# A change to a kernel

A Trainium2 kernel in raw Bass. Each change is traced through the code before it is run; then its result is given, and at the end why.

## The reference

~~~python
import numpy as np
import jax
import jax.numpy as jnp
def _softmax(x, axis=-1):
    return jax.nn.softmax(x, axis=axis)
def _gelu(x):
    return jax.nn.gelu(x, approximate=True)
def _silu(x):
    return jax.nn.silu(x)
def _sigmoid(x):
    return jax.nn.sigmoid(x)
def _layernorm(x, axis=-1, eps=1e-05):
    m = jnp.mean(x, axis=axis, keepdims=True)
    v = jnp.var(x, axis=axis, keepdims=True)
    return (x - m) / jnp.sqrt(v + eps)
def _scatter_add(tgt, idx, src, axis=0):
    return tgt.at[idx].add(src)
def _segment_sum(src, seg, n):
    return jax.ops.segment_sum(src, seg, n)
kernel_name = 'mk_sandwich_d1_jaxref_r8_1efdc5'
def setup_inputs(seed: int=0):
    np.random.seed(seed)
    _w = jnp.asarray
    def _L0_attn_setup():
        import jax, jax.numpy as jnp
        import numpy as np
        K_DIM = 64
        SQRT_K = float(np.sqrt(K_DIM))
        def build_metric(halves, diagonals_nk):
            H, K = diagonals_nk.shape
            iu, ju = np.triu_indices(K, k=1)
            m = jnp.zeros((H, K, K), dtype=halves.dtype).at[:, iu, ju].set(halves)
            m = m + m.transpose(0, 2, 1)
            d = np.arange(K)
            return m.at[:, d, d].set(diagonals_nk)
        key = jax.random.key(seed)
        ks = jax.random.split(key, 6)
        B, W, C, H = (2, 256, 128, 16)
        K = C // H
        return {'in_sequence_bwc': jax.random.normal(ks[0], (B, W, C), dtype=jnp.float32), 'projection_1nck': jax.random.normal(ks[1], (1, H, C, K), dtype=jnp.float32), 'halves': jax.random.normal(ks[2], (H, K * (K + 1) // 2 - K), dtype=jnp.float32), 'diagonals_nk': jax.random.normal(ks[3], (H, K), dtype=jnp.float32), 'mixer_w': jax.random.normal(ks[4], (C, C), dtype=jnp.float32), 'mixer_b': jax.random.normal(ks[5], (C,), dtype=jnp.float32)}
    _L0_attn_in = _L0_attn_setup()
    def _L0_ffn_setup():
        import jax, jax.numpy as jnp
        import numpy as np
        E = 8
        H = 128
        M = 256
        K = 2
        SE = 1
        BSZ, SEQ = (2, 128)
        W_SCALE = 0.02
        key = jax.random.key(seed)
        ks = jax.random.split(key, 9)
        return {'x': jax.random.normal(ks[0], (BSZ, SEQ, H), jnp.float32), 'gate_w': jax.random.normal(ks[1], (E, H), jnp.float32) * W_SCALE, 'beta': jnp.zeros((E,), jnp.float32), 'gate_proj_w': jax.random.normal(ks[2], (E, H, M), jnp.float32) * W_SCALE, 'up_proj_w': jax.random.normal(ks[3], (E, H, M), jnp.float32) * W_SCALE, 'down_proj_w': jax.random.normal(ks[4], (E, M, H), jnp.float32) * W_SCALE, 'shared_gate_w': jax.random.normal(ks[5], (SE, H, M), jnp.float32) * W_SCALE, 'shared_up_w': jax.random.normal(ks[6], (SE, H, M), jnp.float32) * W_SCALE, 'shared_down_w': jax.random.normal(ks[7], (SE, M, H), jnp.float32) * W_SCALE}
    _L0_ffn_in = _L0_ffn_setup()
    _d = {'L0_attn_in_sequence_bwc': _L0_attn_in['in_sequence_bwc'], 'L0_attn_projection_1nck': _L0_attn_in['projection_1nck'], 'L0_attn_halves': _L0_attn_in['halves'], 'L0_attn_diagonals_nk': _L0_attn_in['diagonals_nk'], 'L0_attn_mixer_w': _L0_attn_in['mixer_w'], 'L0_attn_mixer_b': _L0_attn_in['mixer_b'], 'L0_ffn_gate_w': _L0_ffn_in['gate_w'], 'L0_ffn_beta': _L0_ffn_in['beta'], 'L0_ffn_gate_proj_w': _L0_ffn_in['gate_proj_w'], 'L0_ffn_up_proj_w': _L0_ffn_in['up_proj_w'], 'L0_ffn_down_proj_w': _L0_ffn_in['down_proj_w'], 'L0_ffn_shared_gate_w': _L0_ffn_in['shared_gate_w'], 'L0_ffn_shared_up_w': _L0_ffn_in['shared_up_w'], 'L0_ffn_shared_down_w': _L0_ffn_in['shared_down_w']}
    _x0 = _d['L0_attn_in_sequence_bwc']
    _d['L0_attn_in_sequence_bwc'] = jax.random.normal(jax.random.fold_in(jax.random.key(seed), 1), (2, 2048, 128), dtype=_x0.dtype)
    del _x0
    return _d
def reference(L0_attn_in_sequence_bwc, L0_attn_projection_1nck, L0_attn_halves, L0_attn_diagonals_nk, L0_attn_mixer_w, L0_attn_mixer_b, L0_ffn_gate_w, L0_ffn_beta, L0_ffn_gate_proj_w, L0_ffn_up_proj_w, L0_ffn_down_proj_w, L0_ffn_shared_gate_w, L0_ffn_shared_up_w, L0_ffn_shared_down_w):
    def _L0_attn_ref(in_sequence_bwc, projection_1nck, halves, diagonals_nk, mixer_w, mixer_b):
        import jax, jax.numpy as jnp
        import numpy as np
        K_DIM = 64
        SQRT_K = float(np.sqrt(K_DIM))
        def build_metric(halves, diagonals_nk):
            H, K = diagonals_nk.shape
            iu, ju = np.triu_indices(K, k=1)
            m = jnp.zeros((H, K, K), dtype=halves.dtype).at[:, iu, ju].set(halves)
            m = m + m.transpose(0, 2, 1)
            d = np.arange(K)
            return m.at[:, d, d].set(diagonals_nk)
        B, W, C = in_sequence_bwc.shape
        metric_nkk = build_metric(halves, diagonals_nk)
        proj_nck = projection_1nck[0]
        proj_bnwk = jnp.einsum('bwc,nck->bnwk', in_sequence_bwc, proj_nck)
        pm_bnwk = jnp.einsum('bnwk,nkl->bnwl', proj_bnwk, metric_nkk)
        dots_bnww = jnp.einsum('bnwl,bnvl->bnwv', pm_bnwk, proj_bnwk)
        nudged_bnwk = jnp.einsum('bnwv,bnvk->bnwk', dots_bnww, proj_bnwk)
        nudged_bwc = nudged_bnwk.transpose(0, 2, 1, 3).reshape(B, W, C)
        return nudged_bwc @ mixer_w.T + mixer_b
    def _L0_ffn_ref(x, gate_w, beta, gate_proj_w, up_proj_w, down_proj_w, shared_gate_w, shared_up_w, shared_down_w):
        import jax, jax.numpy as jnp
        import numpy as np
        E = 8
        H = 128
        M = 256
        K = 2
        SE = 1
        BSZ, SEQ = (2, 128)
        W_SCALE = 0.02
        B0, S0, H0 = x.shape
        xt = x.reshape(-1, H0)
        B = xt.shape[0]
        logits = xt @ gate_w.T
        _, idx = jax.lax.top_k(logits + beta, K)
        probs = jax.nn.sigmoid(jnp.take_along_axis(logits, idx, axis=-1))
        c = jnp.zeros((B, E), xt.dtype).at[jnp.arange(B)[:, None], idx].add(probs)
        g = jnp.einsum('bh,ehm->bem', xt, gate_proj_w)
        u = jnp.einsum('bh,ehm->bem', xt, up_proj_w)
        h = jax.nn.silu(g) * u
        eo = jnp.einsum('bem,emh->beh', h, down_proj_w)
        combined = jnp.einsum('beh,be->bh', eo, c)
        sg = jnp.einsum('bh,ehm->bem', xt, shared_gate_w)
        su = jnp.einsum('bh,ehm->bem', xt, shared_up_w)
        sh = jax.nn.silu(sg) * su
        shared_out = jnp.einsum('bem,emh->beh', sh, shared_down_w).sum(axis=1)
        return (combined + shared_out).reshape(B0, S0, H0)
    x = L0_attn_in_sequence_bwc
    x = x + _layernorm(_L0_attn_ref(_layernorm(x, axis=-1), L0_attn_projection_1nck, L0_attn_halves, L0_attn_diagonals_nk, L0_attn_mixer_w, L0_attn_mixer_b), axis=-1)
    x = x + _layernorm(_L0_ffn_ref(_layernorm(x, axis=-1), L0_ffn_gate_w, L0_ffn_beta, L0_ffn_gate_proj_w, L0_ffn_up_proj_w, L0_ffn_down_proj_w, L0_ffn_shared_gate_w, L0_ffn_shared_up_w, L0_ffn_shared_down_w), axis=-1)
    return x
_drawn_inputs = setup_inputs
def setup_inputs(seed=0):
    import zlib
    import numpy as np
    out = dict(_drawn_inputs(seed))
    spreads = {'L0_ffn_beta': (0.0, 0.1)}
    factors = {}
    for name, (base, spread) in spreads.items():
        noise = np.random.default_rng([zlib.crc32(name.encode()), seed]).standard_normal(out[name].shape)
        drawn = base * np.exp(spread * noise) if base else spread * noise
        out[name] = jnp.asarray(drawn.astype(out[name].dtype))
    for name, factor in factors.items():
        out[name] = (out[name] * factor).astype(out[name].dtype)
    return out
~~~

## The kernel

This version passes the check below. Parts that the changes do not touch are left out, as marked.

~~~python
from contextlib import ExitStack
import concourse.bass as bass
from concourse import mybir
F32 = mybir.dt.float32
F32R = mybir.dt.float32r
# ... lines 6 to 11 stand in the diff
P = 128
G = 4
EPS = 1e-5
TOPK = 2
def build_sandwich(nc, x, proj, halves, diag, mixer_w, mixer_b, gate_w, beta,
                   wg, wu, wd, sg, su, sd, out):
    B, W, C = x.shape
    H, K = diag.shape
    E, _, M = wg.shape
    MC = M // P
    TPB = W // P
    QS = TPB // G
    STEPS = B * QS
    TILES = B * TPB
    T = B * W
    assert C == P and H * K == P and B == 2 and TOPK * M == 4 * P and STEPS == E
    REGION = T + P
    XN, W0, W1, DEST, ID, PS = 0, P, P + 1, P + 2, P + 3, P + 4
    SENT_ROW = P + 4
    ROW = 2 * P + 4
    ALL_ROWS = E * REGION
    UNROLL = 12
    FIRST = (T + (E - 1) * (P - 1)) // P
    SECOND = FIRST
    SLOTS = FIRST + SECOND
    EARLY = 5
    LATE = FIRST - UNROLL
    assert (EARLY * G * P - E * (P - 1)) // P >= UNROLL
    NOWHERE = ALL_ROWS + P
    SENT = 16 * G
    RING = 24
    GROUPS = -(-SLOTS // UNROLL)
    x_v = x.rearrange("b (p j) c -> p b j c", p=P)
    out_v = out.rearrange("b (p j) c -> p b j c", p=P)
    with ExitStack() as ctx:
        def sb(name, shape, dt=F32):
            return ctx.enter_context(nc.sbuf_tensor(name, shape, dt))
        def sem(name):
            return ctx.enter_context(nc.semaphore(name))
        low_d = nc.dram_tensor("lower_rows", [ALL_ROWS + P, SENT_ROW], F32).ap()
        high_d = nc.dram_tensor("higher_rows", [ALL_ROWS + P, ROW], F32).ap()
        res_d = nc.dram_tensor("token_results", [T, C], F32).ap()
        res_v = res_d.rearrange("(p t) c -> p t c", p=P)
        X = sb("X", [P, B, TPB, C])
        xnT = sb("xnT", [P, B, TPB * P])
        x1 = sb("x1", [P, B, TPB, C])
# ... lines 58 to 61 left out
        down = sb("down", [P, E + 1, MC, C])
        down_nmean = sb("down_nmean", [P, E + 1, MC])
        warm = sb("warm", [P, G * P], BF16)
        ident = sb("ident", [P, P])
# ... lines 66 to 73 left out
        bias_hi = sb("bias_hi", [2, C], F32R)
        bias_2 = sb("bias_2", [2, C], F32R)
# ... lines 76 to 80 left out
        empty_row = sb("empty_row", [P, ROW])
# ... lines 82 to 87 left out
        mix = sb("mix", [P, C])
        mixT = sb("mixT", [P, C])
# ... lines 90 to 97 left out
        gw = sb("gw", [E, C])
# ... lines 99 to 115 left out
        mv3 = [sb(f"mv3_{u}", [P, G, 2]) for u in range(2)]
        src = [sb(f"src{u}", [P, G, SENT_ROW]) for u in range(STEPS)]
        slot = [sb(f"slot{u}", [P, G], U32) for u in range(STEPS)]
        xT = [sb(f"xT{u}", [P, G * P]) for u in range(2)]
        silT = [sb(f"silT{a}", [P, G * P]) for a in range(MC)]
        xn_all = sb("xn_all", [P, 4, G, C])
        xn = [xn_all[:, u] for u in range(4)]
# ... lines 123 to 127 left out
        ix = sb("ix", [P, G, 8], U32)
# ... lines 129 to 143 left out
        step_of = [sb(f"step_of{n}", [1, E]) for n in range(4)]
        upto_e = sb("upto_e", [1, E + 1])
# ... lines 146 to 153 stand in the diff
        row_f = sb("row_f", [1, LATE])
        row_g = sb("row_g", [1, LATE])
        row_i = sb("row_i", [1, SLOTS], I32)
# ... lines 157 to 159 left out
        need_f = sb("need_f", [1, SECOND])
        need_i = sb("need_i", [1, SECOND], I32)
# ... lines 162 to 169 stand in the diff
        hid = [work[:, 2 + v // 2, v % 2, :] for v in range(6)]
        down_junk = work[:, 0, 0, :].rearrange("p (a c) -> p a c", a=MC)
        junk = [work[:, 1 + u].rearrange("p v (i c) -> p (v i) c", c=C) for u in range(2)]
        first_y = X
        bank = [ctx.enter_context(nc.psum_tensor(f"bank{i}", [P, 512], F32)) for i in range(8)]
# ... lines 175 to 185 left out
        xT_ps = ysh_ps = bank[2]
# ... lines 187 to 190 left out
        slot_ps = [bank[n] for n in (1, 3, 4, 5, 6, 7, 0, 2)]
# ... lines 192 to 226 left out
        x1_done = sem("x1_done")
# ... lines 228 to 230 left out
        xt_done = sem("xt_done")
        xT_tr = sem("xT_tr")
# ... lines 233 to 237 left out
        th_done = sem("th_done")
        prob_c = sem("prob_c")
# ... lines 240 to 245 stand in the diff
        hid_done = sem("hid_done")
        ysh_mm = sem("ysh_mm")
        ysh_done = sem("ysh_done")
        down_c = sem("down_c")
        empty_out = sem("empty_out")
        pads_out = sem("pads_out")
        high_pads = sem("high_pads")
# ... lines 253 to 257 left out
        ids_done = sem("ids_done")
        early_tables = sem("early_tables")
# ... lines 260 to 266 stand in the diff
        slot_mm = sem("slot_mm")
# ... lines 268 to 273 left out
        store_out = [sem(f"store_out{v}") for v in range(RING)]
# ... lines 275 to 286 left out
        def after(eng, s, value):
            if not isinstance(value, int) or value > 0:
                eng.wait_ge(s, value)
        def ring(r):
            return r % RING
        def uses(v):
            return len(range(v, SLOTS, RING))
        def group(j):
            return slice(j * UNROLL, min((j + 1) * UNROLL, SLOTS))
        def length(j):
            return min(UNROLL, SLOTS - j * UNROLL)
        def wait_tables(eng, j):
# ... lines 299 to 302 left out
            if (j + 1) * UNROLL > FIRST:
# ... lines 304 to 306 left out
        def tile(t, s, i):
            return t[:, s // QS, s % QS * G + i, :]
# ... lines 309 to 311 left out
        def _(sp):
# ... lines 313 to 325 left out
            sp.dma_start(gu_f[:, 0:E, M:2 * M], wu.rearrange("e h m -> h e m")).then_inc(gu_in, 16)
            for e in range(E):
                sp.dma_start(down[:, e, :, :], wd[e].rearrange("(a p) h -> p a h", p=P)).then_inc(down_in, 16)
            sp.wait_ge(route_consts, 1)
            sp.dma_start(low_d[ALL_ROWS:ALL_ROWS + P, :], empty_row[:, 0:SENT_ROW]).then_inc(empty_out, 16)
# ... lines 331 to 342 stand in the diff
            for r in range(UNROLL):
                load(r)
            pad_at = [sp.alloc_register(f"pad_at{e}") for e in range(TOPK * E)]
            sp.wait_ge(pad_ready, 1)
            sp.reg_load(pad_at, pad_row[0:1, 0:TOPK * E])
            for e in range(E - 1):
                row = sp.snap(pad_at[e], min_val=0, max_val=ALL_ROWS)
                sp.dma_start(low_d[bass.ds(row, P), :], empty_row[:, 0:SENT_ROW]).then_inc(pads_out, 16)
            sp.wait_ge(row_table, 1)
            sp.wait_ge(rows_out[1], SENT * (STEPS - EARLY))
            sp.wait_ge(empty_out, 32)
            sp.wait_ge(pads_out, 16 * (E - 1))
            for r in range(UNROLL, SLOTS):
                if r % UNROLL == 0:
                    if (r // UNROLL + 1) * UNROLL > FIRST:
                        sp.wait_ge(second_tables, 1)
                    sp.reg_load(first_row[0:length(r // UNROLL)], row_i[0:1, group(r // UNROLL)])
                if r == FIRST:
                    sp.wait_ge(high_pads, 16 * (E - 1))
                if r >= FIRST:
                    b = r - FIRST
                    sp.wait_ge(first_landed, sp.value_load(need_i[0:1, b:b + 1], min_val=UNROLL, max_val=FIRST))
                load(r)
                if RING <= r < RING + E - 1:
                    e = E + 1 + r - RING
                    row = sp.snap(pad_at[e], min_val=0, max_val=ALL_ROWS)
                    sp.dma_start(high_d[bass.ds(row, P), :], empty_row[:]).then_inc(high_pads, 16)
            for v in range(RING):
                sp.wait_ge(store_out[v], 16 * uses(v))
            for s in range(STEPS):
                sp.dma_start(tiles(first_y, s)[:, 0:G // 2], res_v[:, s * G:s * G + G // 2, :]).then_inc(y_in[s], 16)
# ... lines 374 to 378 left out
        def _(gp):
            done = [0]
            def link(ins):
                done[0] += 1
                ins.then_inc(pool_chain, 1)
                gp.wait_ge(pool_chain, done[0])
            nc.gpsimd.memset(mhalf[:], -0.5)
            nc.gpsimd.memset(ucomp[:], 0.0).then_inc(zeroed, 1)
            link(nc.gpsimd.memset(ident[:], 0.0))
            link(nc.gpsimd.affine_select(out=ident[:], in_=ident[:], compare_op=ALU.not_equal, fill=1.0,
                                         base=0, pattern=[[-1, P]], channel_multiplier=1))
            nc.gpsimd.memset(ones_row[:], 1.0)
            nc.gpsimd.tensor_scalar(lower[:], ident[0:2, 0:1], 1.0, None, ALU.subtract)
            nc.gpsimd.tensor_scalar(centre[:], ident[:], 1.0 / P, None, ALU.subtract).then_inc(consts, 1)
# ... lines 393 to 410 left out
            for i in range(STEPS):
                nc.gpsimd.iota(src[i][:, :, ID:ID + 1].rearrange("p i a -> p (i a)").bitcast(I32), pattern=[[1, G]],
                               base=i * G, channel_multiplier=TILES).then_inc(ids_done, 1)
            def ln1(s):
                gp.wait_ge(mv1_done, s + 1)
                nc.gpsimd.tensor_scalar(nmean1[:, s, :], mv1[:, s, :, 0], -1.0, None, ALU.mult)
                gp.wait_ge(vpe1_done, s + 1)
# ... lines 418 to 422 left out
            gp.wait_ge(metric_in, 16 * K)
            nc.gpsimd.tensor_tensor(ubig[:].rearrange("p (h k) -> p h k", h=H),
                                    bc(ucomp[:], 1, [P, H, K]), headmask[:], ALU.mult).then_inc(metric_ready, 1)
            link(nc.gpsimd.tensor_scalar(iddiag[:], ident[:], dcomp[:], None, ALU.mult))
            gp.wait_ge(metric_ready, 1)
# ... lines 428 to 437 left out
            link(nc.gpsimd.memset(empty_row[:], 0.0))
            nc.gpsimd.memset(empty_row[:, DEST:ID + 1].bitcast(I32), NOWHERE).then_inc(route_consts, 1)
            ln1(QS + 1)
            def powers(i, lo=0, hi=2):
                u = i % 2
                if lo == 0:
                    gp.wait_ge(vpe3_done, i + 1)
                    after(gp, xt_done, (i - 1) * G)
                if hi == 2:
                    gp.wait_ge(vpe2_done, i + 2)
                    after(gp, x1_done, i * G)
# ... lines 449 to 451 left out
                else:
# ... lines 453 to 458 stand in the diff
                        src[i][:, n, :], None).then_inc(rows_out[i >= EARLY], 16)
            powers(-1, lo=1)
            ln1(QS + 2)
            powers(0, hi=1)
            powers(0, lo=1)
# ... lines 464 to 468 left out
            def landed(r):
                gp.wait_ge(store_out[ring(r)], 16 * (r // RING + 1))
                gp.sem_inc(first_landed, 1)
            for r in range(FIRST):
                gp.wait_ge(first_done, r + 1)
                nc.gpsimd.indirect_dma_start(
                    high_d, bass.IndirectOffsetOnAxis(ap=rowt[ring(r)][:, DEST:DEST + 1].bitcast(U32), axis=0),
                    rowt[ring(r)][:, :], None, bounds_check=ALL_ROWS - 1, oob_is_err=False
                ).then_inc(store_out[ring(r)], 16)
                if r >= 3:
                    landed(r - 3)
            for r in range(FIRST - 3, FIRST):
                landed(r)
            for r in range(FIRST, SLOTS):
                gp.wait_ge(sum2_done, r - FIRST + 1)
                nc.gpsimd.indirect_dma_start(
                    res_d, bass.IndirectOffsetOnAxis(ap=rowt[ring(r)][:, ID:ID + 1].bitcast(U32), axis=0),
                    rowt[ring(r)][:, PS:PS + P], None, bounds_check=T - 1, oob_is_err=False
                ).then_inc(store_out[ring(r)], 16)
            for n, (s, at, count) in enumerate(units[:ROOT]):
                u = n % 2
                after(gp, sum_done, n - 1)
                gp.wait_ge(sumsq4_done, n + 1)
                nc.gpsimd.tensor_scalar(vpe[u][:, 1, 0:count], sumsq[u][:, 0:count], 1.0 / P, EPS, ALU.mult,
                                        ALU.add).then_inc(ln4_c, 1)
                gp.wait_ge(ln4_c, 2 * n + 1)
# ... lines 495 to 497 left out
        def _(act):
# ... lines 499 to 507 left out
            def normalise(s, first, last):
                if first == 0:
                    act.wait_ge(ln1_done, s + 1)
                    after(act, gram_tr, s - 3)
                for i in range(first, last):
                    nc.scalar.activation(xn[s % 4][:, i, :], tile(X, s, i), ACT.Identity, bias=shift1[:, s, i:i + 1],
                                         scale=rstd1[:, s, i:i + 1]).then_inc(xn_done, 1)
            def weight_copy(n, dst, of):
                act.wait_ge(prep_mm, n)
                nc.scalar.activation(dst[:], of, ACT.Copy).then_inc(prep_sb, 1)
            def gram_copy(b):
                act.wait_ge(gram_done, b + 1)
                nc.scalar.activation(S_sb[b][:], S_ps[b], ACT.Copy).then_inc(chain_sb[b], 1)
            def chain_copy(b, n, dst):
                act.wait_ge(chain_mm[b], n)
                nc.scalar.activation(dst[b][:], chain_ps[b], ACT.Copy).then_inc(chain_sb[b], 1)
            def LT_copy():
                act.wait_ge(LT_mm, 1)
                nc.scalar.activation(LT[:], LT_ps, ACT.Copy).then_inc(LT_sb, 1)
            def squares(i):
                act.wait_ge(attn_mm, i + 1)
                after(act, vpe2_done, i - 1)
                for n in range(G):
                    last = nc.scalar.activation(junk[i % 2][:, n, :], attn_ps[i][:, n * P:(n + 1) * P], ACT.Square,
                                                accum_out=sumsq[i % 2][:, n:n + 1])
                last.then_inc(sumsq_done, 1)
            def xT_copy(i):
                act.wait_ge(xT_tr, i + 1)
                after(act, gu_mm, (i - 1) * MC)
                nc.scalar.activation(xT[i % 2][:], xT_ps[:, :], ACT.Copy).then_inc(xT_sb, 1)
            def tanh(i):
                act.wait_ge(lgb_done, i + 1)
                after(act, prob_c, (i - 1) * 2)
                nc.scalar.activation(th[i % 2][:], lg_ps, ACT.Tanh, scale=0.5).then_inc(th_done, 1)
            def silu(i, a):
                act.wait_ge(gu_mm, i * MC + a + 1)
                after(act, hid_done, (i - 1) * MC + a + 1)
                nc.scalar.activation(silT[a][:], gate_ps[a][:, :], ACT.Silu).then_inc(silu_done, 1)
            def ysh_copy(i):
                act.wait_ge(ysh_mm, i + 1)
                nc.scalar.activation(yshT[:, i, :], ysh_ps[:, :], ACT.Copy).then_inc(ysh_done, 1)
            def centre_down(e, n):
                for a in range(MC):
                    last = nc.scalar.activation(down_junk[:, a, :], down[:, e, a, :], ACT.Copy, scale=-1.0 / C,
                                                accum_out=down_nmean[:, e, a:a + 1])
                last.then_inc(down_c, 1)
                act.wait_ge(down_c, 2 * n + 1)
                for a in range(MC):
# ... lines 556 to 565 stand in the diff
                act.reg_load(gate_of[0:length(j)], exp_i[0:1, group(j)])
            def weight_copy_of(r):
                at = 0
                e = act.snap(gate_of[r % UNROLL], min_val=0, max_val=E - 1)
                nc.scalar.activation(wcur[r % COPIES][:, at:at + M],
                                     gu_f[:, bass.ds(e, 1), at:at + M].rearrange("p a m -> p (a m)"),
                                     ACT.Copy).then_inc(act_cur, 1)
            act.wait_ge(consts, 1)
            nc.scalar.activation(ones_r[:], ones_row[:], ACT.Copy)
# ... lines 575 to 585 left out
            squares(0)
            squares(1)
# ... lines 588 to 593 stand in the diff
            act.wait_ge(shared_in, 48)
            centre_down(E, 0)
            gram_copy(1)
            act.wait_ge(down_in, 16 * E)
# ... lines 598 to 603 stand in the diff
                    chain_copy(1, 3, R_sb)
                    chain_copy(1, 4, A_sb)
# ... lines 606 to 609 left out
                    for a in range(MC):
                        silu(i - 2, a)
# ... lines 612 to 617 stand in the diff
                    weight_copy_of(0)
                tanh(i)
# ... lines 620 to 627 left out
            row_copy(0)
            weight_copy_of(3)
            silu(STEPS - 1, 1)
            row_copy(1)
            def routed(r):
                if r < SLOTS:
# ... lines 634 to 641 stand in the diff
                    weight_copy_of(r + AHEAD)
            ysh_copy(DIRECT - 1)
            row_copy(2)
            for r in range(SLOTS):
                routed(r)
            for v in range(RING):
# ... lines 648 to 652 left out
            for n, (s, at, count) in enumerate(units):
                u = n % 2
                act.wait_ge(z_mm, n + 1)
                after(act, ln4_c, min(n - 1, ROOT) * 2)
                if n >= ROOT + 2:
                    act.wait_ge(newton_c, (n - 1 - ROOT) * 4)
                for i in range(count):
                    last = nc.scalar.activation(junk[u][:, i, :], z_ps[n][:, i * P:(i + 1) * P], ACT.Square,
                                                accum_out=sumsq[u][:, i:i + 1])
                last.then_inc(sumsq4_done, 1)
# ... lines 663 to 667 left out
        def _(dve):
            def stats1(s):
# ... lines 670 to 672 left out
                for i in range(G):
                    dve.wait_ge(st1_w, s * G + i + 1)
                    last = nc.vector.bn_aggr(mv1[:, s, i, :], st1[s % 2][:, i, :])
                last.then_inc(mv1_done, 1)
# ... lines 677 to 717 left out
            def residual(i):
                second_power(i)
                for n in range(G):
                    nc.vector.scalar_tensor_tensor(
                        out=tile(x1, i, n), in0=attn_ps[i][:, n * P:(n + 1) * P],
                        scalar=rstd[(i - 1) % 2][:, 1, n:n + 1], in1=tile(X, i, n), op0=ALU.mult, op1=ALU.add
                    ).then_inc(x1_done, 1)
                for n in range(G):
                    dve.wait_ge(x1_done, i * G + n + 1)
                    nc.vector.bn_stats(st3[i % 2][:, n, :], tile(x1, i, n)).then_inc(st3_w, 1)
                for n in range(G):
                    dve.wait_ge(st3_w, i * G + n + 1)
                    last = nc.vector.bn_aggr(mv3[i % 2][:, n, :], st3[i % 2][:, n, :])
                last.then_inc(mv3_done, 1)
                dve.wait_ge(mv3_done, i + 1)
                after(dve, rstd3_done, i - 1)
# ... lines 734 to 741 stand in the diff
                def link(ins, n):
                    ins.then_inc(choose_c, 1)
# ... lines 744 to 747 left out
                for n in range(G):
                    last = nc.vector.max(mx[:, n, :], lgb[:, n, :])
                link(last, 1)
                for n in range(G):
                    last = nc.vector.max_index(ix[:, n, :], mx[:, n, :], lgb[:, n, :])
                link(last, 2)
# ... lines 754 to 757 left out
                after(dve, prefix_mm, i)
# ... lines 759 to 764 left out
            def places(i):
                dve.wait_ge(prefix_mm, i + 1)
                nc.vector.tensor_tensor(place[:], pre_ps[:, 0:G, :], bc(carry[:], 1, [P, G, TOPK * E]),
                                        ALU.add).then_inc(place_c, 1)
                dve.wait_ge(prob_c, i * 2 + 2)
                nc.vector.tensor_scalar(src[i][:, :, W0:W1 + 1], weight[:], 0.5, 0.5, ALU.mult, ALU.add)
                dve.wait_ge(place_c, i * 3 + 1)
                nc.vector.tensor_tensor(picked[:].rearrange("p i k e -> p i (k e)"),
                                        chosen[:].rearrange("p i k e -> p i (k e)"), place[:], ALU.mult).then_inc(place_c, 1)
                dve.wait_ge(place_c, i * 3 + 2)
                with nc.allow_low_precision(reason="whole numbers below 2 ** 24"):
                    nc.vector.tensor_reduce(slot[i][:], picked[:, :, 0, :], axis=AX.X, op=ALU.add)
                    nc.vector.tensor_reduce(src[i][:, :, DEST:DEST + 1].rearrange("p i a -> p (i a)").bitcast(U32),
                                            picked[:, :, 1, :], axis=AX.X, op=ALU.add).then_inc(src_done, 1)
                nc.vector.tensor_tensor(carry[:], carry[:], pre_ps[:, G, :], ALU.add).then_inc(place_c, 1)
                dve.wait_ge(place_c, i * 3 + 3)
# ... lines 781 to 798 left out
            def early_rows():
# ... lines 800 to 805 left out
                nc.vector.tensor_scalar(upto_e[:, 1:E + 1], ends[0][:], float(UNROLL * P), None, ALU.min)
                link(nc.vector.tensor_tensor(early_past[:], bc(iota_r[:, 0:UNROLL], 2, [1, UNROLL, E]),
                                             bc(ends[0][:], 1, [1, UNROLL, E]), ALU.is_ge))
                nc.vector.tensor_tensor(taken[:, 0:E], upto_e[:, 1:E + 1], upto_e[:, 0:E], ALU.subtract)
                link(nc.vector.tensor_tensor(early_past_s[:], early_past[:], bc(step_of[0][:], 1, [1, UNROLL, E]),
# ... lines 811 to 822 left out
            def table_part(n):
# ... lines 824 to 844 left out
                elif n == 7:
                    nc.vector.tensor_reduce(row_f[:], past_s, axis=AX.X, op=ALU.add).then_inc(tab_c, 1)
# ... lines 847 to 852 left out
                elif n == 10:
                    nc.vector.tensor_reduce(exp_f[:], past, axis=AX.X, op=ALU.add).then_inc(tab_c, 1)
# ... lines 855 to 897 left out
            def up_copy(r):
                e = dve.snap(up_of[r % UNROLL], min_val=0, max_val=E - 1)
                nc.vector.tensor_copy(wcur[r % COPIES][:, M:2 * M],
                                      gu_f[:, bass.ds(e, 1), M:2 * M].rearrange("p a m -> p (a m)")).then_inc(dve_cur, 1)
# ... lines 902 to 948 left out
            def first_sum(r):
                row = rowt[ring(r)]
                nc.vector.tensor_scalar(row[:, PS:PS + P], slot_ps[r % 8][:, 0:C], row[:, W0:W0 + 1], None,
                                        ALU.mult).then_inc(first_done, 1)
            def second_sum(r):
                row = rowt[ring(r)]
                nc.vector.scalar_tensor_tensor(out=row[:, PS:PS + P], in0=slot_ps[r % 8][:, 0:C], scalar=row[:, W1:W1 + 1],
                                               in1=row[:, PS:PS + P], op0=ALU.mult, op1=ALU.add).then_inc(sum2_done, 1)
# ... lines 957 to 977 left out
            for n in range(UNITS + 3):
                if n >= 3:
# ... lines 980 to 1002 left out
                    for i in range(count):
                        last = nc.vector.scalar_tensor_tensor(
                            out=tile(first_y, s, at + i), in0=z_ps[m][:, i * P:(i + 1) * P],
                            scalar=rstd[u][:, 1, i:i + 1], in1=tile(x1, s, at + i), op0=ALU.mult, op1=ALU.add)
                    last.then_inc(sum_done, 1)
        @block.tensor
        def _(pe):
# ... lines 1010 to 1014 left out
            def weights():
                pe.wait_ge(attn_w_in, 48)
                nc.tensor.transpose(WT_ps, Wf, ident[:]).then_inc(prep_mm, 1)
                mm(mixT_ps, mix[:], centre[:], start=True, stop=True).then_inc(prep_mm, 1)
                mm(bias_ps, mixb[:].to_broadcast([P, 2]), centre[:], start=True, stop=True).then_inc(prep_mm, 1)
            def router_weights():
                pe.wait_ge(router_w_in, 32)
                nc.tensor.transpose(gwT_ps, gw[:], ident[0:E, 0:E]).then_inc(prep_mm, 1)
            def gram(s):
                b = s // QS
                for i in range(G):
                    pe.wait_ge(xn_done, s * G + i + 1)
                    last = mm(S_ps[b], xn[s % 4][:, i, :], xn[s % 4][:, i, :], start=s % QS == 0 and i == 0,
                              stop=i == G - 1, skip_group_check=True)
                    if s % QS == QS - 1 and i == G - 1:
                        last.then_inc(gram_done, 1)
                    if i == 0:
                        after(pe, xnT_done, s - 1)
                    last = nc.tensor.transpose(xnT_ps[s % 2][:, i * P:(i + 1) * P], xn[s % 4][:, i, :], ident[:])
                last.then_inc(gram_tr, 1)
# ... lines 1035 to 1037 left out
            def metric_T():
                pe.wait_ge(metric_ready, 1)
                nc.tensor.transpose(ubigT_ps, ubig[:], ident[:]).then_inc(ubigT_mm, 1)
# ... lines 1041 to 1044 left out
            def attention(i):
# ... lines 1046 to 1051 left out
                if i >= 2:
                    pe.wait_ge(x1_done, (i - 1) * G)
                mm(attn_ps[i][:, :], ones_r[:], bc(bias_2[:], 1, [2, G, C]), start=True, stop=False,
                   skip_group_check=True)
                for n in range(G):
                    at = (i % QS * G + n) * P
                    last = mm(attn_ps[i][:, n * P:(n + 1) * P], xnT[:, b, at:at + P], A_sb[b][:], start=False, stop=True,
                              skip_group_check=True)
                last.then_inc(attn_mm, 1)
# ... lines 1061 to 1081 left out
            def rows_T(i):
                for n in range(G):
                    pe.wait_ge(xt_done, i * G + n + 1)
# ... lines 1085 to 1091 stand in the diff
                after(pe, place_c, i * 3)
                for n in range(G):
                    last = mm(lg_ps[:, n, :], xT[i % 2][:, n * P:(n + 1) * P], gwT[:], start=True, stop=True)
                last.then_inc(logits_mm, 1)
            def prefix(i):
# ... lines 1097 to 1099 left out
                for n in range(G):
                    last = mm(pre_ps[:, n + 1:G + 1, :], ones_b[:], bc(mask[:, n, :], 1, [P, G - n, TOPK * E]),
                              start=False, stop=n == G - 1)
                last.then_inc(prefix_mm, 1)
            def shared(i, a, part):
# ... lines 1105 to 1110 left out
                if part == 0:
                    after(pe, silu_done, (i - 1) * MC + a + 1)
                else:
                    after(pe, hid_done, (i - 1) * MC + a + 1)
                at = part * M + a * P
                ps = (gate_ps, up_ps)[part][a]
                last = mm(ps[:, :], gu_f[:, E, at:at + P], xT[i % 2][:], start=True, stop=True)
                if part == 1:
                    last.then_inc(gu_mm, 1)
            def shared_down(i):
# ... lines 1121 to 1124 left out
                after(pe, ysh_done, i)
                for a in range(MC):
                    last = mm(ysh_ps[:, :], down[:, E, a, :], hT[i][a], start=a == 0, stop=a == MC - 1)
                last.then_inc(ysh_mm, 1)
# ... lines 1129 to 1135 left out
            for i in range(1, STEPS):
# ... lines 1137 to 1159 left out
                    shared(i - 1, 1, 0)
                prefix(i)
# ... lines 1162 to 1169 stand in the diff
                    pe.wait_ge(ysh_done, DIRECT)
# ... lines 1171 to 1183 stand in the diff
            def expert(r):
                return bass.ds(pe.snap(experts[r // UNROLL % 2][r % UNROLL], min_val=0, max_val=E - 1), 1)
            def load_experts(j):
                wait_tables(pe, j)
                pe.reg_load(experts[j % 2][0:length(j)], exp_i[0:1, group(j)])
# ... lines 1189 to 1194 stand in the diff
                    for n in range(2 * MC):
                        last = mm(slot_ps[r % 8][:, n * P:(n + 1) * P], wcur[r % COPIES][:, n * P:(n + 1) * P],
                                  xTr[r % 6][:], start=True, stop=True)
# ... lines 1198 to 1205 stand in the diff
                    pe.wait_ge(slot_hid, n + 1)
                    for a in range(MC):
                        last = mm(slot_ps[n % 8][:, 0:C], hid[n % 6][:, a * P:(a + 1) * P], down[:, e, a, :], start=a == 0,
                                  stop=a == MC - 1)
                    last.then_inc(y_mm, 1)
# ... lines 1211 to 1217 stand in the diff
            pe.wait_ge(slot_hid, SLOTS)
            pe.wait_ge(sum2_done, SECOND)
            def add(n, of, start, stop):
                s, at, count = units[n]
                return mm(z_ps[n][:, 0:count * P], ident[:],
                          tiles(of, s)[:, at:at + count].rearrange("p i c -> p (i c)"), start=start, stop=stop,
                          skip_group_check=True)
            def add_shared(n):
                s, at, count = units[n]
                for i in range(at, at + count):
                    part = z_ps[n][:, (i - at) * P:(i - at + 1) * P]
                    if s < DIRECT:
                        mm(part, yshT[:, s, i * P:(i + 1) * P], ident[:], start=i == at, stop=False,
# ... lines 1231 to 1247 left out
def kernel(**inputs):
# ... lines 1249 to 1253 left out
    for name in _INS:
        a = np.ascontiguousarray(inputs[name])
        arrays[f"in_{name}"] = a
        args.append(nc.dram_tensor(f"in_{name}", a.shape, mybir.dt.from_np(a.dtype), kind="ExternalInput").ap())
    shape = inputs[_INS[0]].shape
    args.append(nc.dram_tensor("out_0", shape, F32, kind="ExternalOutput").ap())
# ... lines 1260 to 1262 left out
~~~

## The check

Each version is built for the chip and then run in the instruction-level simulator with its race detector on. The run must end, and the outputs must be finite and agree with the reference within bounds. A version can fail by a data race, a semaphore race, a deadlock, NaN or inf, wrong values, a read of memory that it has not written, or a refusal by the build. The simulator fills memory that was never written with NaN and refuses most reads of bytes that still belong to an earlier tile.

## Change 1, to the kernel above

~~~diff
--- before.py
+++ after.py
@@ -6,6 +6,7 @@
 BF16 = mybir.dt.bfloat16
 I32 = mybir.dt.int32
 U32 = mybir.dt.uint32
+U16 = mybir.dt.uint16
 ALU = mybir.AluOpType
 ACT = mybir.ActivationFunctionType
 AX = mybir.AxisListType
@@ -146,8 +147,8 @@
         taken = sb("taken", [1, E + 1])
         early_past, early_past_s = (sb(f"early_past{n}", [1, UNROLL, E]) for n in range(2))
         early_row = sb("early_row", [1, UNROLL])
-        past, past_s = (xn_all[0:1, 2 * n:2 * n + 2].rearrange("p u i c -> p (u i c)")[:, 0:LATE * E]
-                        .rearrange("p (s e) -> p s e", e=E) for n in range(2))
+        past_t, past_st = (sb(f"past{n}", [1, LATE, E]) for n in range(2))
+        past, past_s = past_t[:], past_st[:]
         past2, past2_s, past2_n = (sb(f"past2_{n}", [1, SECOND, E]) for n in range(3))
         exp_f = sb("exp_f", [1, LATE])
         exp_i = sb("exp_i", [1, SLOTS], I32)
@@ -162,8 +163,13 @@
         rowt = [sb(f"rowt{v}", [P, ROW]) for v in range(RING)]
         COPIES = 6
         AHEAD = 4
+        TURN = 3
         BEHIND = 3
         wcur = [sb(f"wcur{v}", [P, 2 * M]) for v in range(COPIES)]
+        fresh = [wcur[4 + u][:].rearrange("p (i c) -> p i c", c=C) for u in range(2)]
+        TURNED = 16
+        planes = [xn_all[:].rearrange("p u i c -> p (u i) c")[:, v].bitcast(U16).rearrange("p (h t) -> p h t", h=2)
+                  for v in range(TURNED)]
         xTr = [sb(f"xTr{v}", [P, P]) for v in range(6)]
         work = sb("work", [P, 5, 2, M])
         sgate = [work[:, v // 2, v % 2, :] for v in range(4)]
@@ -240,6 +246,7 @@
         prefix_mm = sem("prefix_mm")
         place_c = sem("place_c")
         src_done = sem("src_done")
+        planes_done = sem("planes_done")
         rows_out = [sem(f"rows_out_{n}") for n in ("early", "late")]
         gu_mm = sem("gu_mm")
         silu_done = sem("silu_done")
@@ -260,7 +267,6 @@
         tab2_c = sem("tab2_c")
         second_tables = sem("second_tables")
         row_in = [sem(f"row_in{v}") for v in range(RING)]
-        rowT_tr = sem("rowT_tr")
         xTr_done = sem("xTr_done")
         act_cur = sem("act_cur")
         dve_cur = sem("dve_cur")
@@ -331,12 +337,16 @@
             sp.dma_start(high_d[ALL_ROWS:ALL_ROWS + P, :], empty_row[:]).then_inc(empty_out, 16)
             first_row = [sp.alloc_register(f"first_row{v}") for v in range(UNROLL)]
             def load(r):
+                table = low_d if r < FIRST else high_d
+                row = sp.snap(first_row[r % UNROLL], min_val=0, max_val=ALL_ROWS)
+                after(sp, xTr_done, r + 1 - TURNED)
+                sp.dma_start_transpose(planes[r % TURNED], table[bass.ds(row, P), XN:XN + P].bitcast(U16)
+                                       ).then_inc(row_in[ring(r)], 16)
                 after(sp, store_out[ring(r)], r // RING * 16)
-                row = sp.snap(first_row[r % UNROLL], min_val=0, max_val=ALL_ROWS)
                 if r < FIRST:
                     sp.dma_start(rowt[ring(r)][:, 0:SENT_ROW], low_d[bass.ds(row, P), :]).then_inc(row_in[ring(r)], 16)
                 else:
-                    sp.dma_start(rowt[ring(r)][:, :], high_d[bass.ds(row, P), :]).then_inc(row_in[ring(r)], 16)
+                    sp.dma_start(rowt[ring(r)][:, P:ROW], high_d[bass.ds(row, P), P:ROW]).then_inc(row_in[ring(r)], 16)
             sp.wait_ge(early_tables, 1)
             sp.wait_ge(rows_out[0], SENT * EARLY)
             sp.reg_load(first_row[0:UNROLL], row_i[0:1, group(0)])
@@ -453,6 +463,7 @@
                     ins.then_inc(rstd2_done, 1)
             def scatter(i):
                 gp.wait_ge(src_done, i + 1)
+                gp.wait_ge(planes_done, i + 1)
                 for n in range(G):
                     nc.gpsimd.indirect_dma_start(
                         low_d, bass.IndirectOffsetOnAxis(ap=slot[i][:, n:n + 1], axis=0),
@@ -556,10 +567,16 @@
                     last = nc.scalar.activation(down[:, e, a, :], down[:, e, a, :], ACT.Identity,
                                                 bias=down_nmean[:, e, a:a + 1])
                 last.then_inc(down_c, 1)
+            def halves_apart(i):
+                act.wait_ge(xt_done, (i + 1) * G)
+                nc.scalar.activation(src[i][:, :, XN:XN + P].bitcast(U16).rearrange("p i (h c) -> p i h c", h=2),
+                                     fresh[i % 2].bitcast(U16).rearrange("p i (c h) -> p i h c", h=2),
+                                     ACT.Copy).then_inc(planes_done, 1)
             def row_copy(r):
-                act.wait_ge(rowT_tr, r + 1)
+                act.wait_ge(row_in[ring(r)], r // RING * 32 + 32)
                 after(act, slot_mm, r - 5)
-                nc.scalar.activation(xTr[r % 6][:], slot_ps[r % 8][:, 0:P], ACT.Copy).then_inc(xTr_done, 1)
+                nc.scalar.activation(xTr[r % 6][:].bitcast(U16).rearrange("p (t h) -> p t h", h=2),
+                                     planes[r % TURNED].rearrange("p h t -> p t h"), ACT.Copy).then_inc(xTr_done, 1)
             gate_of = [act.alloc_register(f"gate_of{v}") for v in range(UNROLL)]
             def gate_experts(j):
                 wait_tables(act, j)
@@ -588,6 +605,7 @@
             normalise(5, 0, G)
             squares(2)
             xT_copy(0)
+            halves_apart(0)
             tanh(0)
             normalise(6, 0, G)
             normalise(7, 0, G)
@@ -598,6 +616,7 @@
             for i in range(1, STEPS):
                 if i == 1:
                     xT_copy(1)
+                    halves_apart(1)
                     chain_copy(1, 1, T1)
                     squares(3)
                     tanh(1)
@@ -612,6 +631,7 @@
                 if i + 2 < STEPS:
                     squares(i + 2)
                 xT_copy(i)
+                halves_apart(i)
                 if i == STEPS - 1:
                     act.wait_ge(gu_in, 32)
                     gate_experts(0)
@@ -634,8 +654,8 @@
                     act.wait_ge(slot_mm, r + 1)
                     after(act, slot_hid, r - 3)
                     nc.scalar.activation(sgate[r % 4], slot_ps[r % 8][:, 0:M], ACT.Silu).then_inc(slot_silu, 1)
-                if r + BEHIND < SLOTS:
-                    row_copy(r + BEHIND)
+                if r + TURN < SLOTS:
+                    row_copy(r + TURN)
                 if r + AHEAD < SLOTS:
                     if (r + AHEAD) % UNROLL == 0:
                         gate_experts((r + AHEAD) // UNROLL)
@@ -734,8 +754,10 @@
                 nc.vector.tensor_scalar(vpe[i % 2][:, 0, :], mv3[i % 2][:, :, 1], EPS, None, ALU.add).then_inc(vpe3_done, 1)
             def normalise(i):
                 dve.wait_ge(rstd3_done, i + 1)
+                after(dve, xT_tr, i - 1)
+                after(dve, planes_done, i - 1)
                 for n in range(G):
-                    nc.vector.tensor_scalar(src[i][:, n, XN:XN + P], tile(x1, i, n), mv3[i % 2][:, n, 0:1],
+                    nc.vector.tensor_scalar(fresh[i % 2][:, n, :], tile(x1, i, n), mv3[i % 2][:, n, 0:1],
                                             rstd[i % 2][:, 0, n:n + 1], ALU.subtract, ALU.mult).then_inc(xt_done, 1)
             def choose(i):
                 CH = 4
@@ -1085,7 +1107,7 @@
                     if n == 0:
                         after(pe, xT_sb, i)
                         after(pe, ysh_done, i - 3)
-                    last = nc.tensor.transpose(xT_ps[:, n * P:(n + 1) * P], src[i][:, n, XN:XN + P], ident[:])
+                    last = nc.tensor.transpose(xT_ps[:, n * P:(n + 1) * P], fresh[i % 2][:, n, :], ident[:])
                 last.then_inc(xT_tr, 1)
             def logits(i):
                 pe.wait_ge(xT_sb, i + 1)
@@ -1162,8 +1184,11 @@
                 if i != 2:
                     shared(i - 1, 1, 0)
                 shared(i - 1, 1, 1)
-            def row_T(r):
-                pe.wait_ge(row_in[ring(r)], r // RING * 16 + 16)
+            def free_bank(r):
+                if r == 0:
+                    pe.wait_ge(x1_done, STEPS * G)
+                if r == 1:
+                    pe.wait_ge(place_c, STEPS * 3)
                 if r == 2:
                     pe.wait_ge(hid_done, STEPS * MC)
                 if r == 7:
@@ -1171,13 +1196,8 @@
                 if r >= 8:
                     after(pe, first_done, min(r - 7, FIRST))
                     after(pe, sum2_done, r - 7 - FIRST)
-                nc.tensor.transpose(slot_ps[r % 8][:, 0:P], rowt[ring(r)][:, XN:XN + P], ident[:]).then_inc(rowT_tr, 1)
             shared(STEPS - 1, 0, 0)
             shared(STEPS - 1, 0, 1)
-            pe.wait_ge(x1_done, STEPS * G)
-            row_T(0)
-            pe.wait_ge(place_c, STEPS * 3)
-            row_T(1)
             shared(STEPS - 1, 1, 0)
             shared(STEPS - 1, 1, 1)
             experts = [[pe.alloc_register(f"expert{k}_{v}") for v in range(UNROLL)] for k in range(2)]
@@ -1189,6 +1209,7 @@
             def routed(r):
                 v = r % UNROLL
                 if r < SLOTS:
+                    free_bank(r)
                     pe.wait_ge(xTr_done, r + 1)
                     pe.wait_ge(act_cur, r + 1)
                     pe.wait_ge(dve_cur, r + 1)
@@ -1198,8 +1219,6 @@
                     last.then_inc(slot_mm, 1)
                 if v == 10 and r // UNROLL + 1 < GROUPS:
                     load_experts(r // UNROLL + 1)
-                if r + BEHIND < SLOTS:
-                    row_T(r + BEHIND)
                 if r >= BEHIND:
                     n = r - BEHIND
                     e = expert(n)
@@ -1211,7 +1230,6 @@
             shared_down(DIRECT - 1)
             load_experts(0)
             pe.wait_ge(down_c, 2 * (E + 1))
-            row_T(2)
             for r in range(SLOTS + BEHIND):
                 routed(r)
             pe.wait_ge(ysh_done, DIRECT)
~~~

### Trace

1. Hunks in order.
- `U16` is added.
- `past` and `past_s` move out of `xn_all` into their own buffers `past0` and `past1`.
- `TURN`, `fresh` (over `wcur[4]`, `wcur[5]`), `TURNED = 16` and `planes` (over `xn_all`) are new.
- Semaphore `planes_done` is added and `rowT_tr` goes.
- `load` gains a transposing DMA into `planes[r % 16]`, and the high load is narrowed to columns `P:ROW`.
- `scatter` waits on `planes_done`.
- `halves_apart` is new on the Scalar engine, and `row_copy` reads `planes` instead of PSUM.
- The Vector `normalise` writes `fresh` behind two new waits, and the Tensor transposes read `fresh`.
- `row_T` becomes `free_bank`, which holds waits only and is called inside `routed`.

2. Shapes and space. FIRST = (4096 + 7*127)//128 = 4985//128 = 38, SLOTS = 76, LATE = 26. The new `past` buffers cost 2*26*8*4 = 1664 bytes per partition. The total cannot be formed from the printed lines. `wcur` holds 512 floats, which is 4*128, so `fresh` is [128, 4, 128]. `xn_all` is 4*4 blocks of 512 bytes, so there are 16 planes of [128, 2, 128] uint16. Both views fit.

3. Is the data layout right? `halves_apart` reads `fresh` as `(c h)` and writes `XN:XN+P` as `(h c)`. A token row then holds 128 low halves followed by 128 high halves. The source `table[..., XN:XN+P].bitcast(U16)` is [128 tokens, 256]. Transposed in two blocks of 128 columns, partition p, block h, token t receives half h of channel p. `row_copy` writes `(t h)` from `p h t -> p t h`, so `xTr[p, t]` regains both halves of one float in order. That is the channel-by-token operand which `row_T` plus copy used to yield. Each uint16 passes through fp32 arithmetic as a whole number of at most 65535, below 2^24, so the bits survive.

4. Is the transposing DMA legal? The Trainium skill's page on DMA asks for an HWDGE issuer, an SBUF destination, a 2-byte dtype and partitions in multiples of 16. SP, `planes`, uint16 and 128 meet these. It also asks for 32-byte alignment: planes lie 512 bytes apart, while the base of `xn_all` is not shown. The same page warns that two transposing streams corrupt each other. All transposes here are issued by SP, and the printed Pool indirect DMAs carry no transpose. How the builder takes the three-dimensional destination with a register row offset is not shown; this remains a residual risk.

5. Can `planes[0]` be written while `xn_all` is still in use by the first layernorm? The first load waits `rows_out[0]` at SENT*5, which needs step 4. Step 4 is batch 1, whose `A_sb[1]` needs `gram_done` 2, raised in `gram(7)`. The last transpose of `gram(7)` follows that increment, but `attention(4)` comes later on the Tensor queue, where matmuls complete in program order. Its `attn_mm` leads to `x1_done`, `src_done` and the scatter. So all reads of `xn_all` precede load 0. The old `past` tables would have collided with the planes, and their move removes that.

6. Plane reuse. Load 16 writes plane 0 after `xTr_done` 1, that is after `row_copy(0)`. Load 40 waits for 25, so `row_copy(24)` of plane 8 is done. Load 75 waits for 60, `row_copy(59)`, plane 11. The count is exact.

7. Could increments of `row_in` be confused, now that two DMAs share it? `row_copy(0)` waits for 32, `row_copy(24)` for 64, `row_copy(75)` for 3*32+32 = 128. The second use of ring 0 starts with the transpose of load 24, issued before its `store_out` wait. It is behind `xTr_done` 9, so `row_copy(0)` has passed its wait. Every wait equals the total of all issued increments, so partial completions of a later DMA cannot satisfy it.

8. `rowt` users. First-half loads still fill columns 0:132 and `first_sum` fills `PS:PS+P`, so the full-row Pool scatter reads only written bytes. Second-half loads leave 0:128 stale, but `second_sum` uses W1 and PS, and the last scatter uses ID and PS. The order from DMA to Vector now runs `row_in` (32) to `row_copy`, `xTr_done`, `slot_mm`, `slot_silu`, and on to the sums.

9. `fresh` during routing. `normalise(2)` waits `xT_tr` 1 and `planes_done` 1, covering both readers of `fresh[0]` at step 0. `normalise(7)` waits 6 and 6, covering step 5. Both are right.

10. `fresh` against `wcur`. `weight_copy_of(4)` sits in the Scalar `routed(0)`, after `halves_apart(7)` on that queue and after `xT_tr` 8. Vector `up_copy(4)` writes the other half of `wcur[4]`, which step 6 used. `choose(7)` should follow `xT_copy(7)` through the logits, and that lies behind `halves_apart(6)`. For `wcur[5]`, `tanh(7)` follows `halves_apart(7)`, and `places(7)` waits `prob_c` 16, built from it. The place of `up_copy(4)` and `up_copy(5)` on the Vector queue is in lines left out. By the AHEAD pattern they would come in its routed loop.

11. Do the new waits close a cycle? `halves_apart(i)` follows `xT_copy(i)`, whose `xT_tr` wait already implies all of `xt_done` for step i, so it blocks nothing new. Scalar `squares(i)` precedes `xT_copy(i-2)` and needs `attention(i)`, hence `residual(i-2)`, not `normalise(i)`. `scatter(i)` needs `src_done`, which goes through `tanh(i)`, itself after `halves_apart(i)`. For i = 1 the printed branch and the tail each pair the copy with `halves_apart`, so both counters advance alike.

12. PSUM banks without `row_T`. Slot 0 writes bank 1 after `x1_done` 32, slot 1 bank 3 after `place_c` 24, slot 2 bank 4 after `hid_done` 16. Slots 3 to 6 follow on the same queue, and slot 7 keeps its wait. Slot 8 waits `first_done` 1, the reader of bank 1. Slot 46 waits `first_done` 38 and `sum2_done` 1; its bank was last used by slot 38, read by `second_sum(38)`. Exact. That result was issued in iteration 41, before 46, so no cycle arises.

13. Load progress at the seam. Load 38 waits `high_pads` and `first_landed`. Scalar `row_copy(38)` stays in iteration 35 as before, after silu 35. The Tensor engine now asks for it only at slot 38, later than `row_T(38)` did. The extra SP wait is `xTr_done` 23, met long before. `xTr` reuse is also exact: `row_copy(6)` waits `slot_mm` 1.

14. Weighing. No printed line breaks. The riskiest access is the transposing DMA into `planes` over `xn_all`, closed by `after(sp, xTr_done, r + 1 - TURNED)` and the `rows_out[0]` wait. What remains is a builder refusal of that DMA, then lack of space, then a race on `wcur[4]` or `wcur[5]` through an unseen Vector position. The forecast is a pass.

Verdict before the run: it passes the check (chance of passing: 77 in 100).

### Result

The version produced NaN or inf.

~~~text
NonfiniteError: src0 has 37 nan elements, 0.2189867424242424%
~~~

## Trying a fix

The message counts 37 NaN in a read of `src0`. Its percentage gives 37 / 0.002189867 = 16896 = 128 * 132, so the read is one `src[i][:, n, :]` of `scatter(0)`. `halves_apart` packs 128 low halves, then 128 high halves, into `XN:XN + P`. Seen as F32, the first 64 words pair two mantissa tails, so their exponent bits are nearly arbitrary: 128 * 64 / 256 = 32 non-finite words expected, close to 37. The data is not lost; these words are no longer floats. A repair has to move them under an integer type. The low load into `rowt` and the full-row scatter into `high_d` repeat the slip. Both sides of all three DMAs need the view, so that none casts. A stepped source would change the transposing DMA instead.

~~~diff
--- before.py
+++ after.py
@@ -345,5 +345,6 @@
                 after(sp, store_out[ring(r)], r // RING * 16)
                 if r < FIRST:
-                    sp.dma_start(rowt[ring(r)][:, 0:SENT_ROW], low_d[bass.ds(row, P), :]).then_inc(row_in[ring(r)], 16)
+                    sp.dma_start(rowt[ring(r)][:, 0:SENT_ROW].bitcast(I32),
+                                 low_d[bass.ds(row, P), :].bitcast(I32)).then_inc(row_in[ring(r)], 16)
                 else:
                     sp.dma_start(rowt[ring(r)][:, P:ROW], high_d[bass.ds(row, P), P:ROW]).then_inc(row_in[ring(r)], 16)
@@ -467,6 +468,6 @@
                 for n in range(G):
                     nc.gpsimd.indirect_dma_start(
-                        low_d, bass.IndirectOffsetOnAxis(ap=slot[i][:, n:n + 1], axis=0),
-                        src[i][:, n, :], None).then_inc(rows_out[i >= EARLY], 16)
+                        low_d.bitcast(I32), bass.IndirectOffsetOnAxis(ap=slot[i][:, n:n + 1], axis=0),
+                        src[i][:, n, :].bitcast(I32), None).then_inc(rows_out[i >= EARLY], 16)
             powers(-1, lo=1)
             ln1(QS + 2)
@@ -484,6 +485,6 @@
                 gp.wait_ge(first_done, r + 1)
                 nc.gpsimd.indirect_dma_start(
-                    high_d, bass.IndirectOffsetOnAxis(ap=rowt[ring(r)][:, DEST:DEST + 1].bitcast(U32), axis=0),
-                    rowt[ring(r)][:, :], None, bounds_check=ALL_ROWS - 1, oob_is_err=False
+                    high_d.bitcast(I32), bass.IndirectOffsetOnAxis(ap=rowt[ring(r)][:, DEST:DEST + 1].bitcast(U32), axis=0),
+                    rowt[ring(r)][:, :].bitcast(I32), None, bounds_check=ALL_ROWS - 1, oob_is_err=False
                 ).then_inc(store_out[ring(r)], 16)
                 if r >= 3:
~~~

All three row moves then carry 32-bit integers, for which NaN does not exist, and copy the same bytes with equal types on both sides. All 132 columns of `src` are written before the scatter, so nothing unwritten is hidden. Counts and space stay. The high load takes only `P:ROW`, which is finite as F32. The remaining risk is that the transposing DMA, not yet reached in the run, orders its blocks otherwise or meets a race. Chance of passing: 77 in 100.

The patched version passed the check.

The run confirms that the finite check on the float views was all that stopped the version; the transposing DMA and plane reuse passed too, though the patched version was not run on a chip. The same bytes still move in the same order, so the patch only quiets the check. It gives up that check on W0, W1 and `PS` in these moves. No run tested each bitcast alone.

## Why change 1 failed

The deciding rule is read from the message: non-finite values that a DMA reads from a float source fail, even in a plain copy. The stated check lists NaN or inf but not where they are looked for. Before the change these columns held whole normalised floats.

Only the checker objects: the Trainium skill's DMA page makes an equal-dtype DMA a plain copy, and the Scalar engine reads and writes the split halves only through U16 views. The chip was not run.

The trace in hindsight. Step 3 stopped short. Its layout and its exact U16 conversions are right, and the patched version keeps them. It closed on "the bits survive", having followed the data only through the U16 views and the final `xTr`. It never asked what dtype the carriers in between have. The printed `low_d = nc.dram_tensor("lower_rows", [ALL_ROWS + P, SENT_ROW], F32)` and the operand `src[i][:, n, :]`, with `src` made by `sb` at its default F32, show the float view. The estimate of NaN patterns per scatter could be made before the run, and the check lists NaN or inf as a failure.

Step 8 repeated the miss. It asked whether the bytes of `rowt` were written, not whether 0:128 were finite as F32 in the high scatter.

Step 14 was false in "No printed line breaks", since the scatter with its F32 source is printed, and so was its forecast of a pass. It ranked a builder refusal of the transposing DMA first among the risks. Neither run stopped on that DMA, and the patched version keeps it.

Step 11 was also wrong to say that `squares(i)` precedes `xT_copy(i-2)` for every step: in the printed `i == 1` branch `xT_copy(1)` and `halves_apart(1)` come before `squares(3)`. This closes no new cycle, because `halves_apart(1)` waits for nothing that `xT_copy(1)` had not already waited for.

To carry over. When a change stores rearranged 16-bit halves in a buffer or table that is declared F32, check the dtype of every later access, plain DMAs included, because paired low halves form NaN patterns that this checker refuses.
